# A change to a kernel

A Trainium2 kernel in raw Bass. Each change is traced through the code before it is run; then its result is given, and at the end why.

## The inputs

The reference program's inputs, by name, type and shape:

~~~text
x: float32 [32, 128, 128]
cond_1024: float32 [32, 128]
L0_cond_Wx: float32 [128, 128]
L0_cond_Wh: float32 [128, 128]
L0_cond_b: float32 [128]
L1_cond_w_q: float32 [128, 128]
L1_cond_b_q: float32 [128]
L1_cond_w_k: float32 [128, 128]
L1_cond_b_k: float32 [128]
L1_cond_w_v: float32 [128, 128]
L1_cond_b_v: float32 [128]
L1_cond_w_o: float32 [128, 128]
L1_cond_b_o: float32 [128]
L1_cond_w_f1: float32 [128, 512]
L1_cond_b_f1: float32 [512]
L1_cond_w_f2: float32 [512, 128]
L1_cond_b_f2: float32 [128]
L1_cond_w_ada: float32 [128, 768]
L1_cond_b_ada: float32 [768]
~~~

## The kernel

This version passes the check below. Parts that the changes do not touch are left out, as marked.

~~~python
import math
import numpy as np
import concourse.bass as bass
from concourse import mybir
from contextlib import ExitStack
F32 = mybir.dt.float32
F16 = mybir.dt.float16
I32 = mybir.dt.int32
ALU = mybir.AluOpType
ACT = mybir.ActivationFunctionType
AX = mybir.AxisListType
N, T, D = 32, 128, 128
H, HD = 16, 8
FF = 512
P = 128
TS = P // N
TILES = 4
STEPS = TS * TILES
GROUPS = T // STEPS
GW = TILES * D
PAIRW = 2 * TILES
NT = GROUPS * TILES
NH3 = 3 * H
VW = HD + 1
QBUFS = 4
ROWG = 4
EPS = 1e-7
EPS2 = EPS * EPS
MAXT = float(np.float32(1.0 - 1e-5))
CLIP = math.atanh(MAXT)
LN_EPS = 1e-6
def _beta(a, b):
    return math.exp(math.lgamma(a) + math.lgamma(b) - math.lgamma(a + b))
BETA_UP = _beta(HD / 2, 0.5) / _beta(D / 2, 0.5)
SCALE = 1.0 / math.sqrt(HD)
def nn(value):
    return max(value, 0) if isinstance(value, int) else value
class Chain:
    def __init__(self, eng, sem):
        self.eng, self.sem, self.base, self.n, self.per = eng, sem, 0, 0, None
    def start(self, step, per=None, behind=0):
        if per is None and isinstance(step, int) and step == 0:
            return
        if self.per is None:
            self.per = per or self.n
        self.base, self.n = self.per * step, behind
    def add(self, ins):
        self.n += 1
        ins.then_inc(self.sem, 1)
    def sync(self):
        self.eng.wait_ge(self.sem, self.base + self.n)
    def link(self, ins):
        self.add(ins)
        self.sync()
def by_pairs(eng, step):
    for u in range(2):
        step(u, u)
    with eng.Fori(1, GROUPS // 2) as i:
        for u in range(2):
            step(2 * i + u, u)
def by_batches(eng, step, peeled):
    for i in range(peeled):
        for u in range(QBUFS):
            step(i, u)
    with eng.Fori(peeled, N // QBUFS - 1) as i:
        for u in range(QBUFS):
            step(i, u)
    for u in range(QBUFS):
        step(N // QBUFS - 1, u)
def uses(i, u):
    return 2 * i + u // 2 + 1
def build(nc, x, cond, Wx, Wh, b, w_q, b_q, w_k, b_k, w_v, b_v, w_o, b_o, w_f1, b_f1, w_f2, b_f2, w_ada, b_ada, out):
    v_dram = nc.dram_tensor("v_scratch", (N, T, H * VW), F32, kind="Internal").ap()
    o_dram = nc.dram_tensor("o_scratch", (N, T, D), F32, kind="Internal").ap()
    ctx = ExitStack()
    with ctx:
        def sb(name, shape, dt=F32):
            return ctx.enter_context(nc.sbuf_tensor(name, shape, dt))
        def sem(name):
            return ctx.enter_context(nc.semaphore(name))
        def tiles(ap):
            return ap.rearrange("p (k d) -> p k d", k=TILES)
# ... lines 83 to 102 left out
        XN = [sb(f"XN{i}", [P, NT]) for i in range(2)]
        QK = sb("QK", [P, N, 8, T], F16)
        U1 = X2
        S = sb("S", [P, 20, NT])
        SI = sb("SI", [P, 2, NT], I32)
        MV = sb("MV", [P, NT, 2])
        LA, LB = sb("LA", [P, NT]), sb("LB", [P, NT])
        USS, RU = sb("USS", [P, NT]), sb("RU", [P, NT])
        R3 = sb("R3", [P, 3, NT])
        AL, BE = sb("AL", [P, NT]), sb("BE", [P, NT])
# ... lines 113 to 120 left out
        SQU = [sb(f"SQU{i}", [P, TILES, D]) for i in range(2)]
        UP = [sb(f"UP{i}", [P, TILES, D]) for i in range(2)]
        uT = [sb(f"uT{i}", [P, GW]) for i in range(2)]
        Tq = [sb(f"Tq{i}", [P, 3, TILES, D]) for i in range(2)]
        SQT = sb("SQT", [P, 3, TILES, D])
        NH = TILES * NH3
        HS = sb("HS", [P, NH + TILES * 3])
        HR = sb("HR", [P, NH + TILES * 3])
        QK12 = [[sb(f"QK12{i}", [P, TILES * H, 4, HD], F16)[:, :, :, :] for i in range(2)]]
        Vaug = sb("Vaug", [P, TILES, H, VW])
        sqt16 = SQT[:, :, :, :].rearrange("p a k d -> p (a k d)").bitcast(F16)
        QKb = [sb(f"QKb{i}", [P, 8, T], F16)[:, :, :] for i in range(2)]
        QKb += [sqt16[:, i * 8 * T:(i + 1) * 8 * T].rearrange("p (g t) -> p g t", g=8) for i in range(2)]
        QD = [Tq[i][:, :, :, :].rearrange("p a k d -> p (a k d)").bitcast(F16)[:, 0:4 * ROWG * T]
# ... lines 135 to 137 left out
        QK12.append([Pb[0][:, :, :, :].rearrange("p j g t -> p (j g t)").bitcast(F16)
                     [:, i * TILES * H * 4 * HD:(i + 1) * TILES * H * 4 * HD].rearrange("p (m b d) -> p m b d", b=4, d=HD)
                     for i in range(2)])
        OTs = x_st
# ... lines 142 to 145 left out
        def place(width):
            taken[0] += width
            return free[:, taken[0] - width:taken[0]]
        GA = place(GROUPS * GW)
# ... lines 150 to 152 left out
        PA = [tiles(place(GW)) for _ in range(2)]
# ... lines 154 to 157 left out
        RV = sb("RV", [P, 6, TILES])
        ps = ctx.enter_context(nc.psum_tensor("ps", [P, 8, 512], F32))
        rnn_w = sem("rnn_w")
        all_w = sem("all_w")
        x_in = [sem(f"x_in{i}") for i in range(2)]
        x_copied = sem("x_copied")
        pool_const = sem("pool_const")
        pool_chain = sem("pool_chain")
        condT_ps = sem("condT_ps")
        cond_ready = sem("cond_ready")
        ada_ps = sem("ada_ps")
        ada_used = sem("ada_used")
        setup_done = sem("setup_done")
        xT_ps = sem("xT_ps")
        xT_copied = sem("xT_copied")
        xw_ready = sem("xw_ready")
        h_ready = sem("h_ready")
        rnn_mm = sem("rnn_mm")
        hT_ready = sem("hT_ready")
        x1_added = sem("x1_added")
        u0_done = sem("u0_done")
        u0_last = sem("u0_last")
        u_stored = sem("u_stored")
        squ_done = sem("squ_done")
        uss_done = sem("uss_done")
        ru_ready = sem("ru_ready")
        ln_ready = sem("ln_ready")
        ru_ready3 = sem("ru_ready3")
        rv_max = sem("rv_max")
        rv_sqrt = sem("rv_sqrt")
        up_ready = sem("up_ready")
        uT_ps = sem("uT_ps")
        uT_copied = sem("uT_copied")
        qkv_ps = sem("qkv_ps")
        t_done = sem("t_done")
        sqt_done = sem("sqt_done")
        hs_ready = sem("hs_ready")
        hr_ready = sem("hr_ready")
        f_ready = sem("f_ready")
        q1_done = sem("q1_done")
        q2_done = sem("q2_done")
        v_ready = sem("v_ready")
        v_out = sem("v_out")
        d_ps = sem("d_ps")
        d_copied = sem("d_copied")
        s_ps = sem("s_ps")
        p_ready = sem("p_ready")
        pv_ps = sem("pv_ps")
        ot_copied = sem("ot_copied")
        qd_ready = sem("qd_ready")
        o4_ps = sem("o4_ps")
        o_norm = sem("o_norm")
        rec_done = sem("rec_done")
        oT_ps = sem("oT_ps")
        oT_copied = sem("oT_copied")
        wo_ps = sem("wo_ps")
        p_done = sem("p_done")
        ga_ready = sem("ga_ready")
        sqp_ready = sem("sqp_ready")
        sqg_ready = sem("sqg_ready")
        xg_ready = sem("xg_ready")
        r3_done = sem("r3_done")
        na_ready = sem("na_ready")
        th_ready = sem("th_ready")
        ab_ready = sem("ab_ready")
        tmp_ready = sem("tmp_ready")
        x2_done = sem("x2_done")
        ax_ready = sem("ax_ready")
        ax2_ready = sem("ax2_ready")
        u0_done3 = sem("u0_done3")
        xs_done3 = sem("xs_done3")
        um_done3 = sem("um_done3")
        ln_ready3 = sem("ln_ready3")
        u_stored3 = sem("u_stored3")
        squ_done3 = sem("squ_done3")
        uss_done3 = sem("uss_done3")
# ... lines 234 to 269 left out
        def dram_pair(ap, i, s):
            v = ap.rearrange("n (i k s) d -> s n i k d", i=GROUPS // 2, s=TS)
            return v[s, :, bass.ds(i, 1), :, :].rearrange("n o k d -> n (o k) d")
        def pair_rows(store, i, s):
            return store[s * N:(s + 1) * N, bass.ds(i * 2 * GW, 2 * GW)].rearrange("n (k d) -> n k d", d=D)
        dram_tile = lambda ap, j, s: ap.rearrange("n (g k s) d -> s n g k d", g=GROUPS, s=TS)[s, :, bass.ds(j, 1), :, :].rearrange("n o k d -> n (o k) d")
        def rows4(ap, width=D):
            return ap.unsqueeze(1).broadcast_to([P, TILES, width])
        def cols(store, j, width):
            return store[:, bass.ds(j * width, width)]
        def per_tile(numbers, j):
            return cols(numbers, j, TILES).unsqueeze(2).broadcast_to([P, TILES, D])
        def heads(par, i):
            return Tq[par][:, i, :, :].rearrange("p k (h d) -> p (k h) d", d=HD)
        @block.sync
        def _(sp):
            def load_x(j, par):
                for s in range(TS):
                    sp.dma_start(tiles(cols(X1, j, GW))[s * N:(s + 1) * N, :, :], dram_tile(x, j, s)).then_inc(x_in[par], 16)
# ... lines 289 to 291 left out
            sp.dma_start(wh_sb[:, :], Wh).then_inc(rnn_w, 16)
            sp.dma_start(b_row[:, :], b.unsqueeze(0)).then_inc(rnn_w, 16)
            load_x(1, 1)
            sp.dma_start(wada_sb[:, :], w_ada).then_inc(all_w, 16)
            for dst, bias in ((ada, b_ada), (bo, b_o), (b1, b_f1), (b2, b_f2), (bqkv[:, 0:D], b_q), (bqkv[:, D:2 * D], b_k), (bqkv[:, 2 * D:3 * D], b_v)):
                sp.dma_start(dst[:, :], bias.unsqueeze(0).broadcast_to([P, bias.shape[0]])).then_inc(all_w, 16)
            for n, w in enumerate((w_q, w_k, w_v)):
                sp.dma_start(wqkv_sb[:, n * D:(n + 1) * D], w).then_inc(all_w, 16)
# ... lines 300 to 306 left out
            def store_v(j, par):
                sp.wait_ge(v_ready, j + 1)
                for s in range(TS):
                    sp.dma_start(dram_tile(v_dram, j, s),
                                 Vaug[s * N:(s + 1) * N, :, :, :].rearrange("n k h c -> n k (h c)")).then_inc(v_out, 16)
# ... lines 312 to 314 left out
            def load_qk(n, buf):
                sp.dma_start(QKb[buf].rearrange("p g t -> p (g t)"),
                             QK[:, bass.ds(n, 1), :, :].rearrange("p o g t -> p (o g t)")).then_inc(qk_in[buf], 16)
            def load_v(n, par):
                sp.dma_start(Vb[par][:, 0:H * VW], v_dram[bass.ds(n, 1), :, :].rearrange("o t c -> (o t) c")).then_inc(v_in[par], 16)
            def store_o(n, par):
                sp.wait_ge(o_norm, n + 1)
                sp.dma_start(o_dram[bass.ds(n, 1), :, :].rearrange("o t d -> (o t) d"), ob[par][:, :]).then_inc(o_out[par], 16)
# ... lines 323 to 326 left out
            def batch(i, u):
                n, par = QBUFS * i + u, u % 2
                last = isinstance(i, int) and i == N // QBUFS - 1
                if not last:
                    sp.wait_ge(s_ps, 2 * n + 2)
                    load_qk(n + QBUFS, u)
                if not (isinstance(n, int) and (n == 0 or n == N - 1)):
                    sp.wait_ge(pv_ps, n)
                    load_v(n + 1, 1 - par)
                if not (isinstance(n, int) and n < 3):
                    store_o(n - 3, 1 - par)
# ... lines 338 to 342 left out
            def load_o(i, par):
                sp.wait_ge(oT_ps, nn(2 * i - 2))
                for s in range(TS):
                    sp.dma_start(o_ld[par][s * N:(s + 1) * N, :].rearrange("n (k d) -> n k d", d=D), dram_pair(o_dram, i, s)).then_inc(o_in[par], 16)
            for i in range(GROUPS // 2):
                load_o(i, i % 2)
            def store_y(i):
                sp.wait_ge(y_done, 2 * i + 2)
                for s in range(TS):
                    sp.dma_start(dram_pair(out, i, s), pair_rows(X2, i, s)).then_inc(y_out, 16)
# ... lines 353 to 356 left out
        def _(pool):
            G = nc.gpsimd
# ... lines 359 to 369 left out
            def copy_x(j, par, loads):
                pool.wait_ge(x_in[par], 64 * loads)
                pool.wait_ge(xT_ps, nn(j - 1))
                G.tensor_tensor(x_st[par][:, :, :], tiles(cols(X1, j, GW)), ones[:, :].unsqueeze(2).broadcast_to([P, TILES, D]),
                                ALU.mult).then_inc(x_copied, 1)
            for j in range(4):
                copy_x(j, j % 2, j // 2 + 1)
            pool.wait_ge(setup_done, 1)
            def modulate(j, par, centred, value):
                pool.wait_ge(centred, value)
                chain1.start(j)
                chain1.link(G.tensor_tensor(U0[par][:, :, :], U0[par][:, :, :], rows4(ada[:, D:2 * D]), ALU.mult))
                G.tensor_tensor(tiles(cols(U1, j, GW)), U0[par][:, :, :], rows4(ada[:, 0:D]), ALU.add).then_inc(u_stored, 1)
            chain1 = Chain(pool, chain_pool)
            def square(j, par):
                pool.wait_ge(u_stored, j + 1)
                pool.wait_ge(uss_done, nn(j - 1))
                G.tensor_tensor(SQU[par][:, :, :], tiles(cols(U1, j, GW)), tiles(cols(U1, j, GW)), ALU.mult).then_inc(squ_done, 1)
            def centre(j, par):
                pool.wait_ge(u_stored, nn(j - 1))
                centre1.start(j)
                centre1.link(G.tensor_tensor(U0[par][:, :, :], tiles(cols(X1, j, GW)), per_tile(LA, j), ALU.mult))
                G.tensor_tensor(U0[par][:, :, :], U0[par][:, :, :], per_tile(LB, j), ALU.subtract).then_inc(u0_done, 1)
            centre1 = Chain(pool, chain_centre)
            def pair(i):
                for u in range(2):
                    copy_x(2 * i + 4 + u, u, i + 3)
                pool.wait_ge(ln_ready, i + 1)
                for u in range(2):
                    centre(2 * i + u, u)
                    modulate(2 * i + u, u, u0_done, 2 * i + u + 1)
                    square(2 * i + u, u)
            pair(0)
            pair(1)
            pool.wait_ge(ln_ready, GROUPS // 2 - 1)
            for u in range(2):
                centre(GROUPS - 4 + u, u)
                modulate(GROUPS - 4 + u, u, u0_done, GROUPS - 3 + u)
                square(GROUPS - 4 + u, u)
            def clip_u(j, par, pair):
                pool.wait_ge(ru_ready, pair + 1)
                pool.wait_ge(uT_ps, nn(j - 1))
                G.tensor_tensor(UP[par][:, :, :], tiles(cols(U1, j, GW)), per_tile(RU, j), ALU.mult).then_inc(up_ready, 1)
            def scale_v(j, par):
                pool.wait_ge(hr_ready, j + 1)
                pool.wait_ge(v_out, 64 * j)
                f = HS[:, 2 * TILES * H:NH].unsqueeze(2).broadcast_to([P, TILES * H, HD])
                G.tensor_tensor(Vaug[:, :, :, 0:HD].rearrange("p k h d -> p (k h) d"), heads(par, 2), f, ALU.mult).then_inc(v_ready, 1)
            def low_parts(j, par):
                pool.wait_ge(q1_done, 2 * j + 2)
                for i in range(2):
                    G.tensor_tensor(QK12[par][i][:, :, 1 + i, :], heads(par, i), QK12[par][i][:, :, 0, :], ALU.subtract).then_inc(low_done, 1)
            def project(j, par, pair=None):
                scale_v(j, par)
                if pair is not None:
                    clip_u(j + 2, par, pair)
                low_parts(j, par)
            for u in range(2):
                clip_u(u, u, 0)
            for u in range(2):
                modulate(GROUPS - 2 + u, u, u0_last, u + 1)
            project(0, 0, 1)
            project(1, 1, 1)
            with pool.Fori(1, GROUPS // 2 - 1) as i:
                for u in range(2):
                    project(2 * i + u, u, i + 1)
            project(GROUPS - 2, 0)
            project(GROUPS - 1, 1)
            def gated(j, par):
                pool.wait_ge(p_done, j + 1)
                G.tensor_tensor(tiles(cols(GA, j, GW)), PA[par][:, :, :], rows4(ada[:, 2 * D:3 * D]), ALU.mult).then_inc(ga_ready, 1)
                pool.wait_ge(ga_ready, j + 1)
                pool.wait_ge(r3_done, nn(j - 1))
                G.tensor_tensor(SQ3[par][:, 2, :, :], tiles(cols(GA, j, GW)), tiles(cols(X1, j, GW)), ALU.mult).then_inc(xg_ready, 1)
            by_pairs(pool, gated)
            pool.wait_ge(ab_ready, 1)
            def update(j, done):
                G.tensor_tensor(tiles(cols(GA, j, GW)), tiles(cols(GA, j, GW)), per_tile(BE, j), ALU.mult).then_inc(done, 1)
            by_pairs(pool, lambda j, par: update(j, tmp_ready))
            def modulate3(j, par):
                pool.wait_ge(u0_done3, j + 1)
                G.tensor_tensor(tiles(cols(U3, j, GW)), tiles(cols(U3, j, GW)), rows4(ada[:, 4 * D:5 * D]), ALU.mult).then_inc(um_done3, 1)
            by_pairs(pool, modulate3)
            def gated2(j, par):
                pool.wait_ge(p2_done, j + 1)
                G.tensor_tensor(tiles(cols(GA, j, GW)), PA[par][:, :, :], rows4(ada[:, 5 * D:6 * D]), ALU.mult).then_inc(ga2_ready, 1)
                pool.wait_ge(ga2_ready, j + 1)
                pool.wait_ge(r32_done, nn(j - 1))
                G.tensor_tensor(SQ3[par][:, 2, :, :], tiles(cols(GA, j, GW)), tiles(cols(X2, j, GW)), ALU.mult).then_inc(xg2_ready, 1)
            def clip_u3(j, par):
                pool.wait_ge(uT_ps3, nn(j - 1))
                G.tensor_tensor(UP[par][:, :, :], tiles(cols(U3, j, GW)), per_tile(RU, j), ALU.mult).then_inc(up_ready3, 1)
            def hidden(j, par):
                clip_u3(j + 2, par)
                gated2(j, par)
            pool.wait_ge(ru_ready3, 1)
            clip_u3(0, 0)
            clip_u3(1, 1)
            hidden(0, 0)
            hidden(1, 1)
            with pool.Fori(1, GROUPS // 2 - 1) as i:
                for u in range(2):
                    hidden(2 * i + u, u)
            gated2(GROUPS - 2, 0)
            gated2(GROUPS - 1, 1)
            pool.wait_ge(ab2_ready, 1)
            by_pairs(pool, lambda j, par: update(j, tmp2_ready))
        @block.scalar
        def _(act):
            A = nc.scalar
            def group(i, par):
                for s in range(STEPS):
                    act.wait_ge(rnn_mm, STEPS * i + s + 1)
                    A.activation(hsT[:, s * N:(s + 1) * N], ps[:, par, s * N:(s + 1) * N], ACT.Tanh).then_inc(h_ready, 1)
            by_pairs(act, group)
            def square_u(j, par, store, stored, summed, squared):
                act.wait_ge(stored, j + 1)
                act.wait_ge(summed, nn(j - 1))
                A.activation(SQU[par][:, :, :], tiles(cols(store, j, GW)), ACT.Square).then_inc(squared, 1)
            for u in range(2):
                square_u(GROUPS - 2 + u, u, U1, u_stored, uss_done, squ_done)
            def copy_uT(j, par, bank, done, readers, count, copied):
                act.wait_ge(done, j + 1)
                act.wait_ge(readers, nn(count))
                A.activation(uT[par][:, :], ps[:, bank, :], ACT.Copy).then_inc(copied, 1)
            def copy_d(j, k):
                act.wait_ge(d_ps, TILES * j + k + 1)
                src = ps[:, 6 + k % 2, :].bitcast(F16).rearrange("p (g s n) -> p g s n", g=8, s=TS)
                dst = QK[:, :, :, bass.ds(STEPS * j + TS * k, TS)].rearrange("p n g s -> p g s n")
                A.activation(dst, src, ACT.Copy).then_inc(d_copied, 1)
            def project(j, par, last=False):
                for k in range(TILES):
                    act.wait_ge(t_done, TILES * j + k + 1)
                    if k == 0:
                        act.wait_ge(hs_ready, j)
                    A.activation(SQT[:, :, k, :], Tq[par][:, :, k, :], ACT.Square).then_inc(sqt_done, 1)
                if not last:
                    copy_uT(j + 1, 1 - par, 1 - par, uT_ps, qkv_ps, TILES * j, uT_copied)
                lag, lag2 = (not (isinstance(j, int) and j < n) for n in (1, 2))
                if lag2:
                    copy_d(j - 2, 2)
                    copy_d(j - 2, 3)
                act.wait_ge(hs_ready, j + 1)
                A.activation(HR[:, :], HS[:, :], ACT.Sqrt).then_inc(hr_sqrt, 1)
                if lag:
                    copy_d(j - 1, 0)
                    copy_d(j - 1, 1)
                act.wait_ge(f_ready, j + 1)
                act.wait_ge(d_ps, nn(TILES * (j - 1)))
                for i in range(2):
                    A.activation(QK12[par][i][:, :, 0, :], heads(par, i), ACT.Copy).then_inc(q1_done, 1)
            copy_uT(0, 0, 0, uT_ps, qkv_ps, 0, uT_copied)
            project(0, 0)
            project(1, 1)
            with act.Fori(1, GROUPS // 2 - 1) as i:
                for u in range(2):
                    project(2 * i + u, u)
            project(GROUPS - 2, 0)
            project(GROUPS - 1, 1, last=True)
            copy_d(GROUPS - 2, 2)
            copy_d(GROUPS - 2, 3)
            for k in range(TILES):
                copy_d(GROUPS - 1, k)
            def exps(n, par):
                for hf in range(2):
                    act.wait_ge(s_ps, 2 * n + hf + 1)
                    act.wait_ge(pv_ps, nn(n - 1))
                    A.activation(Pb[par][:, 2 * hf:2 * hf + 2, :, :].rearrange("p j g q -> p (j g q)"),
                                 ps[:, 2 * hf:2 * hf + 2, :].rearrange("p j c -> p (j c)"),
                                 ACT.Exp, scale=SCALE).then_inc(p_ready, 1)
            exps(0, 0)
            exps(1, 1)
            with act.Fori(1, N // 2) as i:
                for u in range(2):
                    exps(2 * i + u, u)
            def squares(j, par, p_sem, sqp, ga_sem, sqg, summed):
                act.wait_ge(p_sem, j + 1)
                act.wait_ge(summed, nn(j - 1))
                A.activation(SQ3[par][:, 0, :, :], PA[par][:, :, :], ACT.Square).then_inc(sqp, 1)
                act.wait_ge(ga_sem, j + 1)
                A.activation(SQ3[par][:, 1, :, :], tiles(cols(GA, j, GW)), ACT.Square).then_inc(sqg, 1)
            def after_attention(j, par):
                act.wait_ge(oT_ps, j + 1)
                act.wait_ge(wo_ps, nn(j - 1))
                A.activation(oT[par][:, :], ps[:, 3 * par, :], ACT.Copy).then_inc(oT_copied, 1)
                if not (isinstance(j, int) and j == 0):
                    squares(j - 1, 1 - par, p_done, sqp_ready, ga_ready, sqg_ready, r3_done)
            by_pairs(act, after_attention)
            squares(GROUPS - 1, 1, p_done, sqp_ready, ga_ready, sqg_ready, r3_done)
            def tanh(n):
                act.wait_ge(na_ready, n)
                A.activation(S[:, 5, :], S[:, 4, :], ACT.Tanh).then_inc(th_ready, 1)
            tanh(1)
            def scaled(j, dst, src, numbers, done):
                for k in range(TILES):
                    at = bass.ds(j * GW + k * D, D)
                    ins = A.activation(dst[:, at], src[:, at], ACT.Copy, scale=numbers[:, bass.ds(TILES * j + k, 1)])
                ins.then_inc(done, 1)
# ... lines 568 to 570 left out
            by_pairs(act, lambda j, par: scaled(j, U3, X2, LA, xs_done3))
            by_pairs(act, lambda j, par: square_u(j, par, U3, u_stored3, uss_done3, squ_done3))
            def square_v(j, par, k):
                act.wait_ge(v_done, TILES * j + k + 1)
                A.activation(vsq[k % 2], vb[k % 2], ACT.Square, accum_out=ssv[:, par, k:k + 1]).then_inc(vsq_done, 1)
            def copy_vT(j, k):
                act.wait_ge(vT_ps, TILES * j + k + 1)
                act.wait_ge(f2_ps, nn(TILES * j + k - 1))
                A.activation(vT[k % 2], ps[:, 5, :], ACT.Copy).then_inc(vT_copied, 1)
            def root_v(j):
                act.wait_ge(rv_max, j + 1)
                A.activation(RV[:, 1, :], RV[:, 0, :], ACT.Sqrt).then_inc(rv_sqrt, 1)
# ... lines 583 to 614 left out
        def _(dve):
            V = nc.vector
# ... lines 617 to 621 left out
            V.tensor_copy(h0T[:, :], ps[:, 2, 0:N]).then_inc(h_ready, 1)
            V.tensor_copy(cond4[:, :, :], ps[:, 2, 0:N].unsqueeze(1).broadcast_to([P, TS, N])).then_inc(cond_ready, 1)
            def copy_xT(j):
                dve.wait_ge(xT_ps, j + 1)
                dve.wait_ge(xw_ready, j)
                V.tensor_copy(xT_sb[:, :], ps[:, 4, :]).then_inc(xT_copied, 1)
            def add_ada():
                all_rows = {0: 5, 1: 6}
                dve.wait_ge(all_w, 14 * 16)
                for half, bank in all_rows.items():
                    c = 3 * D * half
                    dve.wait_ge(ada_ps, half + 1)
                    V.tensor_tensor(ada[:, c:c + 3 * D], ada[:, c:c + 3 * D], ps[:, bank, 0:3 * D], ALU.add).then_inc(ada_used, 1)
                dve.wait_ge(ada_used, 2)
                for c in (D, 4 * D):
                    V.tensor_scalar_add(ada[:, c:c + D], ada[:, c:c + D], 1.0).then_inc(ada_used, 1)
                dve.wait_ge(ada_used, 4)
                V.memset(carry[:, :], 0.0).then_inc(setup_done, 1)
            def statistics(store, j, par, chain):
                for k in range(TILES):
                    chain.add(V.bn_stats(st[par][:, k, :], store[:, bass.ds(j * GW + k * D, D)]))
            def combine(par, chain):
                chain.sync()
                V.memset(carry[:, 1:2], 0.0)
                for k in range(TILES):
                    chain.add(V.bn_aggr(mv[:, k, :], st[par][:, k, :]))
            def keep(j, chain):
                chain.link(V.tensor_copy(MV[:, bass.ds(TILES * j, TILES), :], mv[:, :, :]))
            def states(j, par):
                bn.start(j)
                dve.wait_ge(hT_ready, j + 1)
                dve.wait_ge(x_copied, j + 1)
                V.tensor_tensor(tiles(cols(X1, j, GW)), tiles(cols(X1, j, GW)), tiles(ps[:, 2 + par, :]), ALU.add).then_inc(x1_added, 1)
                dve.wait_ge(x1_added, j + 1)
                V.memset(carry[:, 0:1], 0.0)
                statistics(X1, j, 0, bn)
                combine(0, bn)
                bn.sync()
                keep(j, bn)
            bn = Chain(dve, chain_bn)
            def rsqrt(dst, src, xh, w, chain):
                chain.add(V.tensor_scalar(xh, src, -0.5, None, ALU.mult))
                chain.link(V.tensor_scalar(dst.bitcast(I32), src.bitcast(I32), -0.5, 1597463007.0, ALU.mult, ALU.add))
                for _ in range(3):
                    chain.link(V.tensor_tensor(w, dst, dst, ALU.mult))
                    chain.link(V.tensor_tensor(w, w, xh, ALU.mult))
                    chain.link(V.scalar_tensor_tensor(dst, w, 1.5, dst, ALU.add, ALU.mult))
# ... lines 669 to 671 left out
                def row(i):
                    return S[:, i, 0:w]
# ... lines 674 to 714 left out
            def sum_u(j, par, squared, summed):
                dve.wait_ge(squared, j + 1)
                V.reduce_sum(cols(USS, j, TILES), SQU[par][:, :, :], AX.X).then_inc(summed, 1)
            def clip_factors(at, w, chain, ready):
                row = lambda i: S[:, i, 0:w]
                chain.link(V.tensor_scalar(row(16), USS[:, at], EPS2, None, ALU.max))
                rsqrt(row(17), row(16), row(18), row(19), chain)
                V.tensor_scalar(RU[:, at], row(17), CLIP, 1.0, ALU.mult, ALU.min).then_inc(ready, 1)
            def row(i):
                return S[:, i, :]
            ln1, clip1, front1 = Chain(dve, chain_ln), Chain(dve, chain_clip), Chain(dve, chain_front)
            def clip_pair(i):
                for u in range(2):
                    sum_u(2 * i + u, u, squ_done, uss_done)
                clip1.start(i)
                dve.wait_ge(uss_done, 2 * i + 2)
                clip_factors(bass.ds(PAIRW * i, PAIRW), PAIRW, clip1, ru_ready)
            def pair(i, last=False, next_xT=True):
# ... lines 733 to 745 left out
            def front_pair():
                dve.wait_ge(ln_ready, GROUPS // 2)
                for par in range(2):
                    at = (GROUPS - 2 + par)
                    dve.wait_ge(u_stored, GROUPS - 3 + par)
                    front1.link(V.tensor_tensor(U0[par][:, :, :], tiles(cols(X1, at, GW)), per_tile(LA, at), ALU.mult))
                    V.tensor_tensor(U0[par][:, :, :], U0[par][:, :, :], per_tile(LB, at), ALU.subtract).then_inc(u0_last, 1)
# ... lines 753 to 759 left out
                pair(i)
            pair(GROUPS // 2 - 2, next_xT=False)
            pair(GROUPS // 2 - 1, last=True)
            def repeat_parts(j, par):
                dve.wait_ge(low_done, 2 * j + 2)
                q, k = QK12[par]
                V.tensor_copy(q[:, :, 2:4, :].rearrange("p h b d -> p h (b d)"), q[:, :, 0:2, :].rearrange("p h b d -> p h (b d)"))
                V.tensor_copy(k[:, :, 1, :], k[:, :, 0, :])
                V.tensor_copy(k[:, :, 3, :], k[:, :, 2, :]).then_inc(q2_done, 1)
            hd = Chain(dve, chain_heads)
            def project(j, par):
                hd.start(j)
                for k in range(TILES):
                    dve.wait_ge(qkv_ps, TILES * j + k + 1)
                    if k == 0:
                        dve.wait_ge(v_ready, nn(j - 1))
                        dve.wait_ge(low_done, nn(2 * (j - 1)))
                    V.tensor_tensor(Tq[par][:, :, k, :], ps[:, 2 + k, 0:3 * D].rearrange("p (a d) -> p a d", a=3),
                                    bqkv[:, :].rearrange("p (a d) -> p a d", a=3), ALU.add).then_inc(t_done, 1)
                dve.wait_ge(sqt_done, TILES * (j + 1))
                dve.wait_ge(v_ready, j)
                hs, tot = HS[:, 0:NH], HS[:, NH:]
                hd.link(V.reduce_sum(hs, SQT[:, :, :, :].rearrange("p a k (h d) -> p (a k h) d", d=HD), AX.X))
                hd.link(V.reduce_sum(tot, hs.rearrange("p (a h) -> p a h", h=H), AX.X))
                V.tensor_scalar(HS[:, :], HS[:, :], EPS2, None, ALU.max).then_inc(hs_ready, 1)
                if not (isinstance(j, int) and j == 0):
                    repeat_parts(j - 1, 1 - par)
                dve.wait_ge(hr_sqrt, j + 1)
                rh, rt = HR[:, 0:NH], HR[:, NH:]
                hd.add(V.tensor_scalar(rh, rh, 1.0 / CLIP, None, ALU.mult))
                hd.link(V.tensor_scalar(rt, rt, 1.0 / CLIP, 1.0, ALU.mult, ALU.max))
                hd.link(V.tensor_scalar(rt, rt, 1.0 / BETA_UP, None, ALU.mult))
                hd.link(V.tensor_tensor(rh.rearrange("p (a h) -> p a h", h=H), rh.rearrange("p (a h) -> p a h", h=H),
                                        rt.unsqueeze(2).broadcast_to([P, 3 * TILES, H]), ALU.max))
                V.reciprocal(hs, rh).then_inc(hr_ready, 1)
                dve.wait_ge(hr_ready, j + 1)
                f = hs[:, 0:2 * TILES * H].unsqueeze(2).broadcast_to([P, 2 * TILES * H, HD])
                t = Tq[par][:, 0:2, :, :].rearrange("p a k (h d) -> p (a k h) d", d=HD)
                V.tensor_tensor(t, t, f, ALU.mult).then_inc(f_ready, 1)
            project(0, 0)
            clip_pair(GROUPS // 2 - 1)
            project(1, 1)
            with dve.Fori(1, GROUPS // 2) as i:
                for u in range(2):
                    project(2 * i + u, u)
            repeat_parts(GROUPS - 1, 1)
            def mask_q(n, buf, loads):
                par = buf % 2
                dve.wait_ge(qk_in[buf], 16 * loads)
                dve.wait_ge(s_ps, nn(2 * n - 2))
                for g in range(ROWG):
                    ins = V.tensor_scalar(QD[par][:, :, g, :], QKb[buf][:, 0:4, :], mask[:, g:g + 1], None, ALU.mult)
                ins.then_inc(qd_ready, 1)
            def evacuate(n, par):
                dve.wait_ge(pv_ps, n + 1)
                V.tensor_copy(OTs[par][:, :, :], ps[:, 4 + 3 * par, :].rearrange("p (j q) -> p j q", j=4)).then_inc(ot_copied, 1)
            def normal(n, par, sent):
                dve.wait_ge(o4_ps, n + 1)
                o4 = ps[:, 5 + par, :].rearrange("p (h c) -> p h c", c=32)
                V.reciprocal(rec[par][:, :], o4[:, :, HD]).then_inc(rec_done, 1)
                dve.wait_ge(rec_done, n + 1)
                dve.wait_ge(o_out[par], 16 * sent)
                V.scalar_tensor_tensor(ob[par][:, :].rearrange("p (h d) -> p h d", d=HD), o4[:, :, 0:HD], 1.0 / BETA_UP,
                                       rec[par][:, :].unsqueeze(2).broadcast_to([P, H, HD]), ALU.mult, ALU.mult).then_inc(o_norm, 1)
            mask_q(0, 0, 1)
            mask_q(1, 1, 1)
            def batch(i, u):
                n, par = QBUFS * i + u, u % 2
                first, last = (isinstance(i, int) and i == k for k in (0, N // QBUFS - 1))
                if not (last and u >= 2):
                    mask_q(n + 2, (u + 2) % QBUFS, i + 1 + (u + 2) // QBUFS)
                if not (first and u < 1):
                    evacuate(n - 1, 1 - par)
                if not (first and u < 2):
                    normal(n - 2, par, uses(i, u - 2) - 1)
# ... lines 835 to 838 left out
            def sum3(j, par, sqp, sqg, xg, done):
                dve.wait_ge(sqp, j + 1)
                dve.wait_ge(sqg, j + 1)
                dve.wait_ge(xg, j + 1)
                V.reduce_sum(R3[:, :, bass.ds(TILES * j, TILES)], SQ3[par][:, :, :, :], AX.X).then_inc(done, 1)
# ... lines 844 to 875 left out
            def after_attention(j, par):
                dve.wait_ge(wo_ps, j + 1)
                V.tensor_tensor(PA[par][:, :, :], tiles(ps[:, 1 + par, :]), rows4(bo[:, :]), ALU.add).then_inc(p_done, 1)
                if not (isinstance(j, int) and j == 0):
                    sum3(j - 1, 1 - par, sqp_ready, sqg_ready, xg_ready, r3_done)
# ... lines 881 to 905 left out
            def centre(j):
                dve.wait_ge(xs_done3, j + 1)
                V.tensor_tensor(tiles(cols(U3, j, GW)), tiles(cols(U3, j, GW)), per_tile(LB, j), ALU.subtract).then_inc(u0_done3, 1)
            def shift(j):
                dve.wait_ge(um_done3, j + 1)
                V.tensor_tensor(tiles(cols(U3, j, GW)), tiles(cols(U3, j, GW)), rows4(ada[:, 3 * D:4 * D]), ALU.add).then_inc(u_stored3, 1)
            def normalise(j, par):
                centre(j)
                if not (isinstance(j, int) and j == 0):
                    shift(j - 1)
# ... lines 916 to 920 left out
            def v_tile(j, k):
                dve.wait_ge(f1_ps, TILES * j + k + 1)
                dve.wait_ge(vsq_done, nn(TILES * j + k - 1))
                dve.wait_ge(vT_ps, nn(TILES * j + k - 1))
                V.tensor_tensor(vb[k % 2], ps[:, 1 + k, :], b1[:, :], ALU.add).then_inc(v_done, 1)
            rvc = Chain(dve, chain_rv)
            def clip_v(j, par):
                dve.wait_ge(rv_sqrt, j)
                dve.wait_ge(vsq_done, TILES * (j + 1))
                V.tensor_scalar(RV[:, 0, :], ssv[:, par, :], EPS2, None, ALU.max).then_inc(rv_max, 1)
            def second(j, par):
                rvc.start(j)
                dve.wait_ge(rv_sqrt, j + 1)
                rvc.link(V.tensor_scalar(RV[:, 2, :], RV[:, 1, :], 1.0 / CLIP, 1.0, ALU.mult, ALU.max))
                rvc.link(V.reciprocal(RV[:, 4, :], RV[:, 2, :]))
                dve.wait_ge(f2_ps, TILES * (j + 1))
                for k in range(TILES):
                    ins = V.scalar_tensor_tensor(PA[par][:, k, :], ps[:, 6 + par, k * D:(k + 1) * D], RV[:, 4, k:k + 1], b2[:, :],
                                                 ALU.mult, ALU.add)
                ins.then_inc(p2_done, 1)
            def sum2(j, par):
                sum3(j, par, sqp2_ready, sqg2_ready, xg2_ready, r32_done)
            def hidden(j, par):
                lag, lag2 = (not (isinstance(j, int) and j < n) for n in (1, 2))
                v_tile(j, 0)
                if lag:
                    clip_v(j - 1, 1 - par)
                v_tile(j, 1)
                if lag:
                    second(j - 1, 1 - par)
                v_tile(j, 2)
                if lag2:
                    sum2(j - 2, par)
                v_tile(j, 3)
# ... lines 955 to 961 left out
            def add_x1(j):
                dve.wait_ge(ax2_ready, j + 1)
                V.tensor_tensor(cols(X2, j, GW), cols(X2, j, GW), cols(X1, j, GW), ALU.add).then_inc(x1x2_done, 1)
            def add_update(j):
                dve.wait_ge(tmp2_ready, j + 1)
                dve.wait_ge(x1x2_done, j + 1)
                V.tensor_tensor(cols(X2, j, GW), cols(X2, j, GW), cols(GA, j, GW), ALU.add).then_inc(y_done, 1)
            def final(j, par):
                add_x1(j)
                if not (isinstance(j, int) and j == 0):
                    add_update(j - 1)
# ... lines 973 to 975 left out
        def _(pe):
            mm = nc.tensor.matmul
            turn = nc.tensor.transpose
            def x_transpose(j, par, k):
                if k == 0:
                    pe.wait_ge(x_copied, j + 1)
                    pe.wait_ge(xT_copied, j)
                ins = turn(ps[:, 4, k * P:(k + 1) * P], x_st[par][:, k, :], ident[:, :])
                if k == TILES - 1:
                    ins.then_inc(xT_ps, 1)
            def x_transposes(j, par):
                for k in range(TILES):
                    x_transpose(j, par, k)
            def x_product(j, par, k):
                if k == 0:
                    pe.wait_ge(xT_copied, j + 1)
                ins = mm(ps[:, par, k * P:(k + 1) * P], wx_sb[:, :], xT_sb[:, k * P:(k + 1) * P], start=False, stop=False, skip_group_check=True)
                if k == TILES - 1:
                    ins.then_inc(xw_ready, 1)
            def bias(par, k):
                mm(ps[:, par, k * P:(k + 1) * P], b_row[:, :], ones_row[:, :], start=k == 0, stop=False, skip_group_check=True)
            def rnn_step(i, s, par):
                pe.wait_ge(h_ready, STEPS * i + s + 1)
                rhs = hsT[:, (s - 1) * N:s * N] if s else (hsT[:, (STEPS - 1) * N:] if not (isinstance(i, int) and i == 0) else h0T[:, :])
                for c in range(0, D, 32):
                    ins = mm(ps[c:c + 32, par, s * N:(s + 1) * N], wh_sb[:, c:c + 32], rhs, start=False, stop=s == STEPS - 1,
                             skip_group_check=True)
                ins.then_inc(rnn_mm, 1)
            def h_transpose(i, par, k):
                if k == 0:
                    pe.wait_ge(x1_added, nn(i - 1))
                ins = turn(ps[:, 2 + par, k * P:(k + 1) * P], hsT[:, k * P:(k + 1) * P], ident[:, :])
                if k == TILES - 1:
                    ins.then_inc(hT_ready, 1)
# ... lines 1010 to 1018 left out
            def ada_piece(n):
                if n == 0:
                    pe.wait_ge(all_w, 14 * 16)
                    pe.wait_ge(cond_ready, 1)
                ins = mm(ps[:, 5 + n // 3, (n % 3) * D:(n % 3 + 1) * D], cond4[:, :, :].rearrange("p s n -> p (s n)"),
                         wada_sb[:, n * D:(n + 1) * D], start=True, stop=True)
                if n % 3 == 2:
                    ins.then_inc(ada_ps, 1)
# ... lines 1027 to 1053 left out
            def u_transposes(j, par, bank, ready, copied, copies, done):
                pe.wait_ge(ready, j + 1)
                pe.wait_ge(copied, nn(copies))
                for k in range(TILES):
                    ins = turn(ps[:, bank, k * P:(k + 1) * P], UP[par][:, k, :], ident[:, :])
                ins.then_inc(done, 1)
            def split_transposes(j, k, parity):
                if k == 0:
                    pe.wait_ge(q2_done, j + 1)
                pe.wait_ge(d_copied, nn(TILES * j + k - 1))
                dst = ps[:, 6 + k % 2, :].bitcast(F16)
                for g in range(8):
                    h0 = H * k + 4 * (g % 4)
                    src = QK12[parity][g // 4][:, h0:h0 + 4, :, :].rearrange("p h b d -> p (h b d)")
                    ins = turn(dst[:, g * P:(g + 1) * P], src, ident16[:, :])
                ins.then_inc(d_ps, 1)
            def products(j, par, at):
                pe.wait_ge(uT_copied, j + 1)
                for k in at:
                    pe.wait_ge(t_done, nn(TILES * (j - 1) + k + 1))
                    mm(ps[:, 2 + k, 0:3 * D], uT[par][:, k * P:(k + 1) * P], wqkv_sb[:, :], start=True, stop=True).then_inc(qkv_ps, 1)
            def project(j, par, last=0):
                lag, lag2 = (not (isinstance(j, int) and j < n) for n in (1, 2))
                for k in range(2):
                    if lag2:
                        split_transposes(j - 2, 2 + k, par)
                if last < 2:
                    products(j + 1, 1 - par, (0, 1))
                for k in range(2):
                    if lag:
                        split_transposes(j - 1, k, 1 - par)
                if last < 2:
                    products(j + 1, 1 - par, (2, 3))
                if not last:
                    u_transposes(j + 2, par, par, up_ready, uT_copied, j + 1, uT_ps)
            for u in range(2):
                u_transposes(u, u, u, up_ready, uT_copied, 0, uT_ps)
            products(0, 0, range(TILES))
            project(0, 0)
            project(1, 1)
            with pe.Fori(1, GROUPS // 2 - 1) as i:
                for u in range(2):
                    project(2 * i + u, u)
            project(GROUPS - 2, 0, last=1)
            project(GROUPS - 1, 1, last=2)
            for k in range(2):
                split_transposes(GROUPS - 2, 2 + k, 0)
            for k in range(TILES):
                split_transposes(GROUPS - 1, k, 1)
            pe.wait_ge(d_copied, NT)
            pe.wait_ge(t_done, NT)
            def scores(n, buf, hf):
                if hf == 0:
                    pe.wait_ge(qd_ready, n + 1)
                pe.wait_ge(p_ready, nn(2 * n + hf - 1))
                for j in (2 * hf, 2 * hf + 1):
                    ins = mm(ps[:, j, :], QKb[buf][:, 4 + j, :], QD[buf % 2][:, j, :, :].rearrange("p g q -> p (g q)"), start=True, stop=True)
                ins.then_inc(s_ps, 1)
            def weighted(n, par, hf, loads):
                if hf == 0:
                    pe.wait_ge(v_in[par], 16 * loads)
                    pe.wait_ge(ot_copied, nn(n - 1))
                pe.wait_ge(p_ready, 2 * n + hf + 1)
                for j in (2 * hf, 2 * hf + 1):
                    for g in range(ROWG):
                        h = 4 * j + g
                        ins = mm(ps[32 * g:32 * g + 32, 4 + 3 * par, j * T:(j + 1) * T], Vb[par][:, VW * h:VW * h + 32],
                                 Pb[par][:, j, g, :], start=True, stop=True)
                if hf == 1:
                    ins.then_inc(pv_ps, 1)
            def back(n, par):
                pe.wait_ge(ot_copied, n + 1)
                pe.wait_ge(o_norm, nn(n - 1))
                for j in range(4):
                    ins = turn(ps[:, 5 + par, j * P:(j + 1) * P], OTs[par][:, j, :], ident[:, :])
                ins.then_inc(o4_ps, 1)
            def batch(i, u):
                n, par = QBUFS * i + u, u % 2
                first = isinstance(i, int) and i == 0
                for hf in range(2):
                    scores(n, u, hf)
                    if not (first and u < 1):
                        weighted(n - 1, 1 - par, hf, uses(i, u - 1))
                if not (first and u < 2):
                    back(n - 2, par)
# ... lines 1139 to 1143 left out
            def o_transposes(j, par):
                pair = j // 2
                pe.wait_ge(o_in[pair % 2], 64 * (pair // 2 + 1))
                pe.wait_ge(oT_copied, nn(j - 1))
                for k in range(TILES):
                    at = TILES * par + k
                    ins = turn(ps[:, 3 * par, k * P:(k + 1) * P], o_ld[pair % 2][:, at * D:(at + 1) * D], ident[:, :])
                ins.then_inc(oT_ps, 1)
            def o_products(j, par):
                pe.wait_ge(oT_copied, j + 1)
                pe.wait_ge(p_done, nn(j - 1))
                for k in range(TILES):
                    ins = mm(ps[:, 1 + par, k * D:(k + 1) * D], oT[par][:, k * P:(k + 1) * P], wo_sb[:, :], start=True, stop=True)
                ins.then_inc(wo_ps, 1)
# ... lines 1158 to 1163 left out
            def f1(j, k, par):
                if k == 0:
                    pe.wait_ge(uT_copied3, j + 1)
                pe.wait_ge(v_done, nn(TILES * (j - 1) + k + 1))
                mm(ps[:, 1 + k, :], uT[par][:, k * P:(k + 1) * P], w1_sb[:, :], start=True, stop=True).then_inc(f1_ps, 1)
            def v_transposes(j, k):
                pe.wait_ge(v_done, TILES * j + k + 1)
                pe.wait_ge(vT_copied, nn(TILES * j + k))
                for c in range(FF // P):
                    ins = turn(ps[:, 5, c * P:(c + 1) * P], vb[k % 2][:, c * P:(c + 1) * P], ident[:, :])
                ins.then_inc(vT_ps, 1)
            def f2(j, k, par):
                pe.wait_ge(vT_copied, TILES * j + k + 1)
                if k == 0:
                    pe.wait_ge(p2_done, nn(j - 1))
                for c in range(FF // P):
                    ins = mm(ps[:, 6 + par, k * D:(k + 1) * D], vT[k % 2][:, c * P:(c + 1) * P], w2_sb[:, c, :], start=c == 0, stop=c == 3)
                ins.then_inc(f2_ps, 1)
# ... lines 1182 to 1205 left out
_INS = ['x', 'cond_1024', 'L0_cond_Wx', 'L0_cond_Wh', 'L0_cond_b', 'L1_cond_w_q', 'L1_cond_b_q', 'L1_cond_w_k',
        'L1_cond_b_k', 'L1_cond_w_v', 'L1_cond_b_v', 'L1_cond_w_o', 'L1_cond_b_o', 'L1_cond_w_f1', 'L1_cond_b_f1',
        'L1_cond_w_f2', 'L1_cond_b_f2', 'L1_cond_w_ada', 'L1_cond_b_ada']
def kernel(**inputs):
# ... lines 1210 to 1215 left out
    for name in _INS:
        a = _np.ascontiguousarray(inputs[name])
        arrays[f"in_{name}_dram"] = a
        args.append(nc.dram_tensor(f"in_{name}_dram", a.shape, _mybir.dt.from_np(a.dtype), kind="ExternalInput").ap())
    args.append(nc.dram_tensor("out_0_dram", (N, T, D), F32, kind="ExternalOutput").ap())
# ... lines 1221 to 1224 left out
~~~

## The check

Each version is built for the chip and then run in the instruction-level simulator with its race detector on. The run must end, and the outputs must be finite and agree with the reference within bounds. A version can fail by a data race, a semaphore race, a deadlock, NaN or inf, wrong values, a read of memory that it has not written, or a refusal by the build. The simulator fills memory that was never written with NaN and refuses most reads of bytes that still belong to an earlier tile. The race detector takes semaphore waits and drains, with what follows from them, as order. Queue order serves between TensorE's matmuls and transposes, except in the row-tile case below; on another engine it does not order a compute instruction's write after an earlier compute instruction's read, whatever the distance. It also counts as data races, when nothing orders them, two engines on one PSUM bank and 32-partition quadrant, reads included; two matmuls from different row tiles of one tiling mode into one bank and quadrant; and two Pool instructions in which different Q7 cores both read or both write the same 16 partitions, the cores being counted from each operand's start partition. A wait on an engine's compute instruction covers its earlier compute instructions. Most reads of SBUF or PSUM bytes last written under another tensor's name are refused, padding included.

## Change 1, to the kernel above

~~~diff
--- before.py
+++ after.py
@@ -194,6 +194,7 @@
         hs_ready = sem("hs_ready")
         hr_ready = sem("hr_ready")
         f_ready = sem("f_ready")
+        fk_ready = sem("fk_ready")
         q1_done = sem("q1_done")
         q2_done = sem("q2_done")
         v_ready = sem("v_ready")
@@ -410,16 +411,23 @@
                 pool.wait_ge(ru_ready, pair + 1)
                 pool.wait_ge(uT_ps, nn(j - 1))
                 G.tensor_tensor(UP[par][:, :, :], tiles(cols(U1, j, GW)), per_tile(RU, j), ALU.mult).then_inc(up_ready, 1)
+            def scale_k(j, par):
+                pool.wait_ge(hr_ready, j + 1)
+                f = HS[:, TILES * H:2 * TILES * H].unsqueeze(2).broadcast_to([P, TILES * H, HD])
+                G.tensor_tensor(heads(par, 1), heads(par, 1), f, ALU.mult).then_inc(fk_ready, 1)
             def scale_v(j, par):
                 pool.wait_ge(hr_ready, j + 1)
                 pool.wait_ge(v_out, 64 * j)
                 f = HS[:, 2 * TILES * H:NH].unsqueeze(2).broadcast_to([P, TILES * H, HD])
                 G.tensor_tensor(Vaug[:, :, :, 0:HD].rearrange("p k h d -> p (k h) d"), heads(par, 2), f, ALU.mult).then_inc(v_ready, 1)
             def low_parts(j, par):
-                pool.wait_ge(q1_done, 2 * j + 2)
                 for i in range(2):
+                    pool.wait_ge(q1_done, 2 * j + i + 1)
+                    if i:
+                        pool.wait_ge(fk_ready, j + 1)
                     G.tensor_tensor(QK12[par][i][:, :, 1 + i, :], heads(par, i), QK12[par][i][:, :, 0, :], ALU.subtract).then_inc(low_done, 1)
             def project(j, par, pair=None):
+                scale_k(j, par)
                 scale_v(j, par)
                 if pair is not None:
                     clip_u(j + 2, par, pair)
@@ -486,8 +494,6 @@
                 act.wait_ge(stored, j + 1)
                 act.wait_ge(summed, nn(j - 1))
                 A.activation(SQU[par][:, :, :], tiles(cols(store, j, GW)), ACT.Square).then_inc(squared, 1)
-            for u in range(2):
-                square_u(GROUPS - 2 + u, u, U1, u_stored, uss_done, squ_done)
             def copy_uT(j, par, bank, done, readers, count, copied):
                 act.wait_ge(done, j + 1)
                 act.wait_ge(readers, nn(count))
@@ -517,8 +523,12 @@
                 act.wait_ge(f_ready, j + 1)
                 act.wait_ge(d_ps, nn(TILES * (j - 1)))
                 for i in range(2):
+                    if i:
+                        act.wait_ge(fk_ready, j + 1)
                     A.activation(QK12[par][i][:, :, 0, :], heads(par, i), ACT.Copy).then_inc(q1_done, 1)
             copy_uT(0, 0, 0, uT_ps, qkv_ps, 0, uT_copied)
+            for u in range(2):
+                square_u(GROUPS - 2 + u, u, U1, u_stored, uss_done, squ_done)
             project(0, 0)
             project(1, 1)
             with act.Fori(1, GROUPS // 2 - 1) as i:
@@ -793,9 +803,8 @@
                                         rt.unsqueeze(2).broadcast_to([P, 3 * TILES, H]), ALU.max))
                 V.reciprocal(hs, rh).then_inc(hr_ready, 1)
                 dve.wait_ge(hr_ready, j + 1)
-                f = hs[:, 0:2 * TILES * H].unsqueeze(2).broadcast_to([P, 2 * TILES * H, HD])
-                t = Tq[par][:, 0:2, :, :].rearrange("p a k (h d) -> p (a k h) d", d=HD)
-                V.tensor_tensor(t, t, f, ALU.mult).then_inc(f_ready, 1)
+                f = hs[:, 0:TILES * H].unsqueeze(2).broadcast_to([P, TILES * H, HD])
+                V.tensor_tensor(heads(par, 0), heads(par, 0), f, ALU.mult).then_inc(f_ready, 1)
             project(0, 0)
             clip_pair(GROUPS // 2 - 1)
             project(1, 1)
@@ -1088,6 +1097,7 @@
                     u_transposes(j + 2, par, par, up_ready, uT_copied, j + 1, uT_ps)
             for u in range(2):
                 u_transposes(u, u, u, up_ready, uT_copied, 0, uT_ps)
+            pe.wait_ge(x1_added, GROUPS)
             products(0, 0, range(TILES))
             project(0, 0)
             project(1, 1)
~~~

### Trace

1. The hunks, in order.
 - A semaphore `fk_ready` is declared.
 - Pool gains `scale_k`: in place on `heads(par, 1)`, factors `HS[:, 64:128]`, incrementing `fk_ready`. `low_parts` now waits per half on `q1_done` (2j+i+1), plus `fk_ready` for i=1. Pool's `project` calls `scale_k` first.
 - ACT's two `square_u` calls (tiles 6 and 7) move from before `copy_uT(0, ...)` to after it.
 - ACT's second `QK12` copy waits on `fk_ready`.
 - DVE's final multiply shrinks to `heads(par, 0)` with `hs[:, 0:64]`.
 - PE waits `x1_added` at `GROUPS` before `products(0, ...)`.

2. Constants. TS=4, STEPS=16, GROUPS=8, NT=32, TILES*H=64, NH=192. `reduce_sum(hs, ... "p (a k h) d")` places q at 0:64, k at 64:128 and v at 128:192. DVE's new f covers q, `scale_k` covers k and `scale_v` covers v. Each `heads` view is [P, 64, 8] and each f broadcasts to [P, 64, 8]. All values are as before, with each third scaled once.

3. Legality of `scale_k`. Its operands are Tq and HS, both fp32 SBUF on 128 partitions. The Trainium skill's PSUM page keeps GpSimd out of PSUM, and none is touched. Every operand starts at partition 0, so each Q7 core keeps its own 16 partitions.

4. Is Tq's k third complete and free when `scale_k(j)` runs? It waits `hr_ready` j+1. DVE's reciprocal is behind its Tq additions and behind `dve.wait_ge(sqt_done, TILES * (j + 1))`, so ACT's squares have read the unscaled values. For j=0: t_done 1..4, sqt_done 4, hr_ready 1, then Pool. DVE's simultaneous multiply touches only the q third. Order holds on both sides.

5. Do the readers of scaled k wait? ACT's i=1 copy has `act.wait_ge(fk_ready, j + 1)`. Pool's own i=1 subtract waits `fk_ready` too, so the Pool write-then-read is fenced. ACT's i=0 copy waits `f_ready`. Pool's i=0 subtract waits `q1_done` 2j+1, which is ACT's i=0 copy of trip j: values 1 for j=0, 7 for j=3, 15 for j=7. ACT alone increments `q1_done`, in queue order, and the i=0 copy already waited `f_ready`. The early start is therefore sound for `heads(par, 0)`.

6. Does the early i=0 subtract write `QK12[par][0]` while older readers are busy? ACT waits `d_ps` at 4(j-1) before its i=0 copy, so transposes of j-2 are finished; these waited `q2_done`, hence `repeat_parts(j-2)` too. For j=5, d_ps 16 covers tiles 0..3. Pool inherits that through `q1_done`.

7. Reuse of HS. DVE in `project(j+1)` rewrites hs after `dve.wait_ge(v_ready, j+1)`. `scale_v(j)` follows `scale_k(j)` on Pool, and a wait on an engine's instruction covers earlier ones, so the read of 64:128 has ended. DVE's own read of 0:64 in the f multiply needs more than queue order: `sqt_done` at 4(j+2) comes from ACT squares behind ACT's `f_ready` j+1 wait. That still exists for i=0, so the write-after-read is ordered.

8. Reuse of Tq. DVE in `project(j+2)` writes after `low_done` 2(j+1), both halves of tile j. For j+2=2 this is 2; for 7 it is 12. The i=1 subtract is behind `fk_ready` and `q1_done` 2j+2, so ACT's reads are included. QD later aliases Tq; `repeat_parts(7)` waits `low_done` 16 before `mask_q`, covering the new Pool write as well.

9. The moved squares: what did they order? Formerly ACT's `uT_copied` 1 came after `u_stored` 8, which followed `u0_last` 2, which DVE issues after all `states`. So `products(0)` into banks 2..5 sat behind DVE's reads of banks 2 and 3. Now `copy_uT(0)` needs only `uT_ps` 1, from `clip_u(0)` behind `ru_ready` 1. Could PE overwrite bank 3 while `states(7)` reads it? The added `pe.wait_ge(x1_added, GROUPS)` demands 8, and `x1_added` is incremented once per `states`, by the instruction that reads `ps[:, 2 + par, :]`. That closes banks 2 and 3.

10. Banks 4 and 5. Bank 4's reader is `copy_xT`; `x_product(7)` waits `xT_copied` 8 before PE can produce group 7's recurrent results. Bank 5 is read in `add_ada` (and bank 6 too), whose `setup_done` instruction is early on DVE. The exact call order in DVE's `pair` is left out, but `hT_ready` 8 depends on group 7's product, so `x1_added` 8 is later. Banks 6 and 7 are first written by `split_transposes(0)`, behind `q2_done` 1, later still.

11. Banks 0 and 1. `u_transposes(0)` and `(1)` are unchanged and still precede the new wait, with `up_ready` as before. ACT's own `group` reads precede in its queue and PE saw the resulting `h_ready`. ACT's earlier write to uT[0] has no earlier printed user. `u_transposes(2)` into bank 0 waits `uT_copied` 1.

12. Can the new order deadlock? Start: DVE runs its `pair` calls and `front_pair` without any later ACT product; `x1_added` 8 needs `hT_ready` 8 from earlier PE work. Pool issues `clip_u(0)`, `clip_u(1)` with uT_ps 0, then `modulate(6)`, `modulate(7)` on u0_last 1, 2. PE transposes, ACT copies uT, then the squares wait `u_stored` 7, 8 and `uss_done` 5, 6. The sums of tiles 0..5 must be issued before DVE's `project(0, 0)`, because only `clip_pair(3)` is printed after it; `pair` is left out, but the old order also required 6 before `project(0)` could receive any uT. ACT next runs `project(0)`, DVE gets `sqt_done` 4, then `clip_pair(3)` takes squ_done 7 and 8. No cycle.

13. Does the move disturb SQU or `squ_done`? Square(6) writes SQU[0] after uss_done 5, the sum of tile 4; square(7) writes SQU[1] after uss_done 6. Increment 7 from ACT is ordered after Pool's 6 because `u_stored` 7 follows `square(5)` on Pool.

14. Cycle test on `fk_ready`. Pool's `scale_k(j)` needs `hr_ready` j+1. DVE reaches it after `hr_sqrt` j+1, which ACT issues before its fk wait, and after `repeat_parts(j-1)`, which needs `low_done` 2j. `low_parts(j-1)` precedes `scale_k(j)` on Pool and needs only ACT's trip j-1. At j=1: low_done 2, hr_ready 2, fk_ready 2, then q1_done 4. In the last trip, fk_ready reaches 8, equal to ACT's and Pool's last waits. It has a single incrementer.

15. Weighing. Nothing printed stays open. The riskiest new access is PE's earlier `products(0)` into bank 3 beside DVE's `states(7)`, closed by `pe.wait_ge(x1_added, GROUPS)`; next is Pool's in-place k scaling, closed by the `fk_ready` waits. The residual risk lies in unprinted lines of `pair`. The forecast is a pass.

Verdict before the run: it passes the check (chance of passing: 92 in 100).

### Result

The version passed the check.

## Why change 1 passed

A near version failed with a data race:

~~~text
PsumBankConflict: PSUM bank conflict (core 0): PE WRITE(ps) and the earlier DVE READ(ps) both use PSUM bank 3, partitions 0-31, and nothing orders them: the earlier instruction is DVE instruction #306 and engine PE is only synchronized with DVE instructions through #292.
Prior Instruction I-2894 : DVE TensorTensor wait:S[x_copied]>=8 out=[dt.float32@X1_set+3584:[[4096, 128], [1, 512]]] in=[dt.float32@X1_set+3584:[[4096, 128], [1, 512]], dt.float32@ps_set+1536:[[4096, 128], [1, 512]]] op=AluOpType.add  update:S[x1_added]++1
[cut]
~~~

From that version to this one:

~~~diff
--- before.py
+++ after.py
@@ -1098,4 +1098,5 @@
             for u in range(2):
                 u_transposes(u, u, u, up_ready, uT_copied, 0, uT_ps)
+            pe.wait_ge(x1_added, GROUPS)
             products(0, 0, range(TILES))
             project(0, 0)
~~~

The easiest place to break was PSUM bank 3. DVE's `states(7)` reads `ps[:, 2 + par, :]` with par 1. `products(0, 0, range(TILES))` writes `ps[:, 2 + k, 0:3 * D]`, which is bank 3 at k=1.

In the kernel before the change, no line on PE ordered the two directly. ACT's `square_u` for tiles 6 and 7 stood ahead of `copy_uT(0, ...)` and waited `u_stored` 7 and 8. Those values follow DVE's `u0_last`, which is behind the last `states`. Hence `uT_copied` 1, which `products(0)` waits for, implied that the read was over. The change puts `copy_uT(0, ...)` first, so `uT_copied` 1 no longer carries that.

`pe.wait_ge(x1_added, GROUPS)` replaces it: the add that reads the bank makes the eighth increment.

The near version differs only by lacking that line. Its message names the pair's DVE side: I-2894, reading `ps_set+1536` (bank 3), writing `X1_set+3584` (tile 7) and updating `x1_added`, with PE synchronized only through DVE #292 while the read is #306. The PE writer is cut off; it is likely the k=1 product. The rule, two engines on one bank and quadrant with reads counted, comes from the message and the stated check; the Trainium skill's PSUM page describes the same collision as a hardware error.

The new Pool scaling of k is held by the `fk_ready` waits on ACT and Pool.

The trace in hindsight. The forecast was right. Step 9 decided it: it found what the moved squares had ordered and the wait that replaces it.

Step 10 is false in "Banks 6 and 7 are first written by `split_transposes(0)`": `ada_piece` writes `ps[:, 5 + n // 3, ...]`, bank 6 for n from 3 to 5. Step 14 is false in "needs only ACT's trip j-1": `low_parts(j-1)` also waits `fk_ready` j, from Pool's own `scale_k(j-1)`, which needs DVE's `hr_ready` j. Neither changes the outcome.

Steps 10 and 12 rested partly on the left-out `pair`. Step 11's "PE saw the resulting `h_ready`" rested on left-out PE lines: the last printed PE wait is 128, while the final tanh makes 129. The pass settles these for the simulator.

To carry over. When blocks are reordered on one engine, list the waits that used to stand ahead of each increment there, and check whether another engine relied on them for a PSUM bank; here `uT_copied` 1 had silently covered DVE's last read of bank 3.
